# A change to a kernel

A Trainium2 kernel in Tile. Each change is traced through the code before it is run; then its result is given, and at the end why.

## The reference

~~~python
import numpy as np
import jax
import jax.numpy as jnp
def _softmax(x, axis=-1):
    return jax.nn.softmax(x, axis=axis)
def _gelu(x):
    return jax.nn.gelu(x, approximate=True)
def _silu(x):
    return jax.nn.silu(x)
def _sigmoid(x):
    return jax.nn.sigmoid(x)
def _layernorm(x, axis=-1, eps=1e-5):
    m = jnp.mean(x, axis=axis, keepdims=True)
    v = jnp.var(x, axis=axis, keepdims=True)
    return (x - m) / jnp.sqrt(v + eps)
def _scatter_add(tgt, idx, src, axis=0):
    return tgt.at[idx].add(src)
def _segment_sum(src, seg, n):
    return jax.ops.segment_sum(src, seg, n)
kernel_name = 'mk_conv_preact_d2_conv_nhwc384_e00607'
def setup_inputs(seed: int = 0):
    np.random.seed(seed)
    _w = jnp.asarray
    def _rec_inputs():
        import jax
        import jax.numpy as jnp
        _gk = jax.random.key(seed)
        x = -0.000357 + 1 * jax.random.normal(jax.random.fold_in(_gk, 1), (16, 56, 56, 384), jnp.float32)
        return x
    x = _rec_inputs()
    def _L0_conv_setup():
        import math
        import jax, jax.numpy as jnp
        import numpy as np
        WINDOW = 7
        N_HEAD = 12
        DIM_HEAD = 32
        DIM = 384
        SHIFT = True
        BATCH, H, W = (16, 56, 56)
        def _create_mask(ws, d, upper_lower, left_right):
            m = np.zeros((ws * ws, ws * ws), dtype=np.float32)
            if upper_lower:
                m[-d * ws:, :-d * ws] = 1
                m[:-d * ws, -d * ws:] = 1
            if left_right:
                m = m.reshape(ws, ws, ws, ws)
                m[:, -d:, :, :-d] = float('-inf')
                m[:, :-d, :, -d:] = float('-inf')
                m = m.reshape(ws * ws, ws * ws)
            return m
        _D = WINDOW // 2
        UL_MASK = jnp.asarray(_create_mask(WINDOW, _D, True, False) > 0)
        LR_MASK = jnp.asarray(_create_mask(WINDOW, _D, False, True) > 0)
        def _pos_index():
            idx = np.stack(np.meshgrid(np.arange(WINDOW), np.arange(WINDOW), indexing='ij'), -1).reshape(-1, 2)
            dist = idx[None, :, :] - idx[:, None, :] + (WINDOW - 1)
            return jnp.asarray(dist[..., 0] * (2 * WINDOW - 1) + dist[..., 1])
        POS = _pos_index()
        key = jax.random.key(seed)
        k1, k2, k3, k4, k5 = jax.random.split(key, 5)
        scale = 1.0 / math.sqrt(DIM)
        return {'x': jax.random.normal(k1, (BATCH, H, W, DIM), dtype=jnp.float32), 'w_qkv': jax.random.normal(k2, (3 * N_HEAD * DIM_HEAD, DIM), dtype=jnp.float32) * scale, 'w_out': jax.random.normal(k3, (DIM, N_HEAD * DIM_HEAD), dtype=jnp.float32) * scale, 'b_out': jax.random.normal(k4, (DIM,), dtype=jnp.float32) * 0.01, 'rel_pos_table': jax.random.normal(k5, ((2 * WINDOW - 1) ** 2, N_HEAD), dtype=jnp.float32) * 0.02}
    _L0_conv_all = _L0_conv_setup()
    _L0_conv_in = {k: v for k, v in _L0_conv_all.items() if k in ('w_qkv', 'w_out', 'b_out', 'rel_pos_table', )}
    del _L0_conv_all
    def _L1_conv_setup():
        import jax, jax.numpy as jnp
        import numpy as np
        from jax import lax
        key = jax.random.key(seed)
        k1, k2 = jax.random.split(key)
        x = jax.random.normal(k1, (16, 112, 112, 384), dtype=jnp.float32)
        w = jax.random.normal(k2, (3, 3, 384, 1), dtype=jnp.float32)
        return {'x': x, 'w': w}
    _L1_conv_all = _L1_conv_setup()
    _L1_conv_in = {k: v for k, v in _L1_conv_all.items() if k in ('w', )}
    del _L1_conv_all
    return {
        "x": x,
        "L0_conv_w_qkv": _L0_conv_in["w_qkv"],
        "L0_conv_w_out": _L0_conv_in["w_out"],
        "L0_conv_b_out": _L0_conv_in["b_out"],
        "L0_conv_rel_pos_table": _L0_conv_in["rel_pos_table"],
        "L1_conv_w": _L1_conv_in["w"],
    }
def reference(x, L0_conv_w_qkv, L0_conv_w_out, L0_conv_b_out, L0_conv_rel_pos_table, L1_conv_w):
    import jax
    import jax.numpy as jnp
    def _L0_conv_ref(x, w_qkv, w_out, b_out, rel_pos_table):
        import math
        import jax, jax.numpy as jnp
        import numpy as np
        WINDOW = 7
        N_HEAD = 12
        DIM_HEAD = 32
        DIM = 384
        SHIFT = True
        BATCH, H, W = (16, 56, 56)
        def _create_mask(ws, d, upper_lower, left_right):
            m = np.zeros((ws * ws, ws * ws), dtype=np.float32)
            if upper_lower:
                m[-d * ws:, :-d * ws] = 1
                m[:-d * ws, -d * ws:] = 1
            if left_right:
                m = m.reshape(ws, ws, ws, ws)
                m[:, -d:, :, :-d] = float('-inf')
                m[:, :-d, :, -d:] = float('-inf')
                m = m.reshape(ws * ws, ws * ws)
            return m
        _D = WINDOW // 2
        UL_MASK = jnp.asarray(_create_mask(WINDOW, _D, True, False) > 0)
        LR_MASK = jnp.asarray(_create_mask(WINDOW, _D, False, True) > 0)
        def _pos_index():
            idx = np.stack(np.meshgrid(np.arange(WINDOW), np.arange(WINDOW), indexing='ij'), -1).reshape(-1, 2)
            dist = idx[None, :, :] - idx[:, None, :] + (WINDOW - 1)
            return jnp.asarray(dist[..., 0] * (2 * WINDOW - 1) + dist[..., 1])
        POS = _pos_index()
        b, height, width, _ = x.shape
        hs, ws = (height // WINDOW, width // WINDOW)
        roll = -(WINDOW // 2)
        if SHIFT:
            x = jnp.roll(x, (roll, roll), axis=(1, 2))
        qkv = x @ w_qkv.T
        q, k, v = jnp.split(qkv, 3, axis=-1)
        def resh(t):
            t = t.reshape(b, hs, WINDOW, ws, WINDOW, N_HEAD, DIM_HEAD)
            return t.transpose(0, 5, 1, 3, 2, 4, 6).reshape(b, N_HEAD, hs * ws, WINDOW * WINDOW, DIM_HEAD)
        q, k, v = (resh(q), resh(k), resh(v))
        score = jnp.einsum('bhwqd,bhwkd->bhwqk', q, k) / math.sqrt(DIM_HEAD)
        rel = rel_pos_table[POS]
        score = score + rel.transpose(2, 0, 1)[None, :, None]
        if SHIFT:
            score = score.at[:, :, -ws:].set(jnp.where(UL_MASK, -jnp.inf, score[:, :, -ws:]))
            score = score.at[:, :, ws - 1::ws].set(jnp.where(LR_MASK, -jnp.inf, score[:, :, ws - 1::ws]))
        attn = jax.nn.softmax(score, axis=-1)
        out = jnp.einsum('bhwqk,bhwkd->bhwqd', attn, v)
        out = out.reshape(b, N_HEAD, hs, ws, WINDOW, WINDOW, DIM_HEAD)
        out = out.transpose(0, 2, 4, 3, 5, 1, 6).reshape(b, height, width, N_HEAD * DIM_HEAD)
        out = out @ w_out.T + b_out
        if SHIFT:
            out = jnp.roll(out, (-roll, -roll), axis=(1, 2))
        return out
    def _L1_conv_ref(x, w):
        import jax, jax.numpy as jnp
        import numpy as np
        from jax import lax
        kh, kw, C, mult = w.shape
        w_clip = jnp.clip(w, -1.0, 1.0)
        binary_kernel = w_clip + lax.stop_gradient(jnp.sign(w_clip) - w_clip)
        k = binary_kernel.reshape(kh, kw, 1, C * mult)
        out = lax.conv_general_dilated(x, k, window_strides=(1, 1), padding='SAME', rhs_dilation=(1, 1), dimension_numbers=('NHWC', 'HWIO', 'NHWC'), feature_group_count=C)
        return out
    def _gn(v, G=32, eps=1e-5):
        B_, H_, W_, C_ = v.shape
        g = v.reshape(B_, H_, W_, G, C_ // G)
        m = jnp.mean(g, axis=(1, 2, 4), keepdims=True)
        s = jnp.var(g, axis=(1, 2, 4), keepdims=True)
        return ((g - m) / jnp.sqrt(s + eps)).reshape(v.shape)
    def _ln_c(v, eps=1e-6):
        m = jnp.mean(v, axis=-1, keepdims=True)
        s = jnp.var(v, axis=-1, keepdims=True)
        return (v - m) / jnp.sqrt(s + eps)
    def _ln_t(v, eps=1e-5):
        m = jnp.mean(v, axis=-1, keepdims=True)
        s = jnp.var(v, axis=-1, keepdims=True)
        return (v - m) / jnp.sqrt(s + eps)
    def _to_tokens(v):
        B_, H_, W_, C_ = v.shape
        return v.reshape(B_, H_ * W_, C_)
    def _from_tokens(t, like):
        return t.reshape(like.shape)
    x = x + _L0_conv_ref(_gn(x), L0_conv_w_qkv, L0_conv_w_out, L0_conv_b_out, L0_conv_rel_pos_table)
    x = x + _L1_conv_ref(_gn(x), L1_conv_w)
    return x
~~~

## The kernel

This version passes the check below.

~~~python
import math
from contextlib import ExitStack
import concourse.bass as bass
import concourse.tile as tile
from concourse import mybir
from concourse.masks import make_identity
from concourse._compat import with_exitstack
F32 = mybir.dt.float32
AF = mybir.ActivationFunctionType
ALU = mybir.AluOpType
AX = mybir.AxisListType
WIN = 7
SHIFT = WIN // 2
GROUPS = 32
EPS = 1e-5
NEG = -1.0e30
def group_blocks(nch, gsize, P=128):
    n = nch // P
    return [
        (k, m)
        for m in range(n)
        for k in range(n)
        if (k * P) // gsize <= ((m + 1) * P - 1) // gsize and (m * P) // gsize <= ((k + 1) * P - 1) // gsize
    ]
@with_exitstack
def kernel_body(
    ctx: ExitStack,
    tc: tile.TileContext,
    x: bass.AP,
    w_qkv: bass.AP,
    w_out: bass.AP,
    b_out: bass.AP,
    rel_table: bass.AP,
    w_dw: bass.AP,
    gmat: bass.AP,
    wmask: bass.AP,
    out: bass.AP,
):
    nc = tc.nc
    P = 128
    B, H, W, C = x.shape
    NH = rel_table.shape[1]
    D = C // NH
    NC = C // P
    HPC = P // D
    T = WIN * WIN
    NS = H // WIN
    NW = W // WIN
    ST = WIN * W
    UW = 4
    UPS = NW // UW
    NU = NS * UPS
    HT = 64
    BR = 8
    NB = H // BR
    BT = BR * W
    R = W + SHIFT
    LT = 2 * W
    LB = BR // 2
    LG = 2
    QSCALE = 1.0 / math.sqrt(D)
    REL = 2 * WIN - 1
    blocks = group_blocks(C, C // GROUPS)
    const = ctx.enter_context(tc.tile_pool(name="const", bufs=1))
    io = ctx.enter_context(tc.tile_pool(name="io", bufs=4))
    two = ctx.enter_context(tc.tile_pool(name="two", bufs=2))
    vpool = ctx.enter_context(tc.tile_pool(name="v", bufs=7))
    ptpool = ctx.enter_context(tc.tile_pool(name="pt", bufs=4))
    hpool = ctx.enter_context(tc.tile_pool(name="hp", bufs=6))
    small = ctx.enter_context(tc.tile_pool(name="small", bufs=2))
    ps_s = ctx.enter_context(tc.tile_pool(name="ps_s", bufs=1, space=bass.MemoryType.PSUM))
    ps = ctx.enter_context(tc.tile_pool(name="ps", bufs=4, space=bass.MemoryType.PSUM))
    def bank(name):
        return ps.tile([P, 512], F32, tag="mm", name=name)
    ident = const.tile([P, P], F32, tag="ident", name="ident")
    make_identity(nc, ident)
    gm_sb = const.tile([P, len(blocks), P], F32, tag="gm", name="gm_sb")
    nc.scalar.dma_start(gm_sb, gmat)
    bo_sb = const.tile([P, NC], F32, tag="bo", name="bo_sb")
    for c in range(NC):
        nc.scalar.dma_start(bo_sb[:, c : c + 1], b_out[c * P : (c + 1) * P].unsqueeze(1))
    power = const.tile([P, NC], F32, tag="power", name="power")
    nc.gpsimd.memset(power, -0.5)
    wq_t = const.tile([P, NC, 3 * C], F32, tag="wq", name="wq_t")
    wo_t = const.tile([P, NC, C], F32, tag="wo", name="wo_t")
    dw_t = const.tile([P, NC, 9], F32, tag="dw", name="dw_t")
    bias = const.tile([P, 2, NH, 2, T], F32, tag="bias", name="bias")
    xes = [const.tile([P, NC, R, R], F32, tag=f"xe{n}", name=f"xe{n}") for n in range(2)]
    xn = const.tile([P, NC, NW, HT], F32, tag="xn", name="xn")
    qk = const.tile([P, 2 * NC, ST + HT - T], F32, tag="qk", name="qk")
    nc.gpsimd.memset(xn, 0.0)
    nc.gpsimd.memset(qk[:, :, ST:], 0.0)
    es = [const.tile([P, NH, 2, HT], F32, tag=f"e{n}", name=f"e{n}") for n in range(2)]
    for e in es:
        nc.gpsimd.memset(e, 0.0)
    def load_weights():
        for dst, src in ((wq_t, w_qkv), (wo_t, w_out)):
            for r in range(src.shape[0] // P):
                wl = io.tile([P, LG, C], F32, tag="io", name="wl")
                nc.scalar.dma_start(wl[:, 0, :], src[r * P : (r + 1) * P, :])
                pw = bank("pw")
                for c in range(NC):
                    nc.tensor.transpose(pw[:, c * P : (c + 1) * P], wl[:, 0, c * P : (c + 1) * P], ident)
                nc.vector.tensor_copy(
                    dst[:, :, r * P : (r + 1) * P], pw[:, : NC * P].rearrange("p (c q) -> p c q", c=NC)
                )
    def load_depthwise():
        wl = [io.tile([P, LG, C], F32, tag="io", name=f"dwl{n}")[:9, 0, :] for n in range(3)]
        nc.scalar.dma_start(wl[0], w_dw.rearrange("a b c o -> (a b) (c o)"))
        nc.vector.tensor_scalar(wl[1], wl[0], -1.0, 1.0, ALU.max, ALU.min)
        nc.vector.tensor_scalar(wl[0], wl[1], 0.0, None, ALU.is_gt)
        nc.vector.tensor_scalar(wl[2], wl[1], 0.0, None, ALU.is_lt)
        nc.vector.tensor_tensor(wl[0], wl[0], wl[2], ALU.subtract)
        nc.vector.tensor_tensor(wl[0], wl[0], wl[1], ALU.subtract)
        nc.vector.tensor_tensor(wl[0], wl[0], wl[1], ALU.add)
        pw = bank("pdw")
        for c in range(NC):
            nc.tensor.transpose(pw[:, c * 9 : (c + 1) * 9], wl[0][:, c * P : (c + 1) * P], ident[:9, :9])
        nc.vector.tensor_copy(dw_t, pw[:, : NC * 9].rearrange("p (c t) -> p c t", c=NC))
    def load_bias():
        rel = io.tile([P, LG * C], F32, tag="io", name="rel")[:, : T * NH]
        nc.gpsimd.memset(rel, 0.0)
        flat = rel.rearrange("q (a n) -> q a n", a=WIN)
        for q in range(T):
            qr, qc = divmod(q, WIN)
            first = (WIN - 1 - qr) * REL + (WIN - 1 - qc)
            row = rel_table[first : first + 1, :]
            src = bass.AP(
                tensor=row.tensor,
                offset=row.offset,
                ap=[[NH, 1], [REL * NH, WIN], [1, WIN * NH]],
            )
            (nc.gpsimd if q % 2 else nc.scalar).dma_start(flat[q : q + 1], src)
        nc.gpsimd.dma_start(flat[HT : HT + T], flat[0:T])
        mask = io.tile([P, LG * C], F32, tag="io", name="mask")[:, : 2 * T].rearrange("q (v k) -> q v k", v=2)
        nc.gpsimd.memset(mask, 0.0)
        for w in range(2):
            nc.gpsimd.dma_start(mask[w * HT : w * HT + T], wmask[0:T, :, 0:T])
        rel_n = rel.rearrange("q (k j i) -> q i j k", j=NC, i=HPC)
        for v in range(2):
            for w in range(2):
                for i in range(HPC):
                    nc.vector.tensor_tensor(
                        bias[:, v, i * NC : (i + 1) * NC, w, :],
                        rel_n[:, i],
                        mask[:, v].unsqueeze(1).to_broadcast([P, NC, T]),
                        ALU.add,
                    )
    stats, coefs, parts = {}, {}, {}
    def over_group(rhs):
        acc = bank("pg")
        for m in range(NC):
            ks = [(n, k) for n, (k, mm) in enumerate(blocks) if mm == m]
            for n, k in ks:
                nc.tensor.matmul(
                    acc[:, m : m + 1], gm_sb[:, n, :], rhs(k), start=(n == ks[0][0]), stop=(n == ks[-1][0])
                )
        return acc
    def norm_mean(key):
        st = stats.pop(key)
        name = "%d_%d" % key
        mv = small.tile([P, NC, 2], F32, tag="mv", name=f"mv{name}")
        for c in range(NC):
            nc.vector.bn_aggr(mv[:, c, :], st[:, c].rearrange("p s k -> p (s k)"))
        pm = over_group(lambda k: mv[:, k, 0:1])
        mean = small.tile([P, NC], F32, tag="mean", name=f"mean{name}")
        nc.vector.tensor_copy(mean, pm[:, :NC])
        dev = small.tile([P, NC], F32, tag="dev", name=f"dev{name}")
        nc.vector.tensor_tensor(dev, mv[:, :, 0], mean, ALU.subtract)
        nc.vector.tensor_tensor(dev, dev, dev, ALU.mult)
        nc.vector.tensor_tensor(dev, dev, mv[:, :, 1], ALU.add)
        parts[key] = (mean, dev)
    def norm_scale(key):
        mean, dev = parts.pop(key)
        name = "%d_%d" % key
        pv = over_group(lambda k: dev[:, k : k + 1])
        var = small.tile([P, NC], F32, tag="var", name=f"var{name}")
        nc.vector.tensor_scalar(var, pv[:, :NC], EPS, None, ALU.add)
        coef = small.tile([P, 2, NC], F32, tag="coef", name=f"coef{name}", bufs=4)
        nc.gpsimd.tensor_tensor(coef[:, 0, :], var, power, ALU.pow)
        nc.vector.scalar_tensor_tensor(coef[:, 1, :], mean, -1.0, coef[:, 0, :], ALU.mult, ALU.mult)
        coefs[key] = coef
    fetched = {}
    def fetch(b, k):
        rows = x[b].rearrange("h w c -> (h w) c")
        n = LG * LT
        for g in range(LB // LG):
            at = (k * (LB // LG) + g) * n
            xl = io.tile([P, LG, C], F32, tag="io", name=f"xl_{b}_{k}_{g}")
            nc.sync.dma_start(xl[:LT], rows[at : at + n, :].rearrange("(t p) c -> p t c", p=LT))
            fetched[b, k, g] = xl
    def load(b, k, c):
        xe = xes[b % 2]
        if (0, b) not in stats:
            stats[0, b] = small.tile([P, NC, NB, 6], F32, tag="st0", name=f"st0_{b}")
        pt = bank(f"pl_{b}_{k}_{c}")
        for t in range(LB):
            g, r = divmod(t, LG)
            nc.tensor.transpose(
                pt[:, t * LT : (t + 1) * LT], fetched[b, k, g][:LT, r, c * P : (c + 1) * P], ident[:LT, :LT]
            )
        view = xe[:, c, k * BR : (k + 1) * BR, 0:W]
        nc.scalar.copy(view, pt[:, :BT].rearrange("p (h w) -> p h w", w=W))
        nc.vector.bn_stats(stats[0, b][:, c, k, :], view)
        if k == NB - 1:
            nc.gpsimd.tensor_copy(xe[:, c, 0:H, W:R], xe[:, c, 0:H, 0:SHIFT])
            nc.gpsimd.tensor_copy(xe[:, c, H:R, :], xe[:, c, 0:SHIFT, :])
    vs, ots, pts = {}, {}, {}
    def normalize(s):
        b, r = divmod(s, NS)
        coef = coefs[0, b]
        r0 = r * WIN + SHIFT
        for c in range(NC):
            nc.scalar.activation(
                xn[:, c, :, :T].rearrange("p w (r c) -> p w r c", r=WIN),
                xes[b % 2][:, c, r0 : r0 + WIN, SHIFT : SHIFT + W].rearrange("p r (w c) -> p w r c", c=WIN),
                AF.Identity,
                bias=coef[:, 1, c : c + 1],
                scale=coef[:, 0, c : c + 1],
            )
    def query_key(s, m):
        pq = bank(f"pq_{s}_{m}")
        for c in range(NC):
            nc.tensor.matmul(
                pq[:, :ST].rearrange("p (w t) -> p w t", t=T),
                wq_t[:, c, m * P : (m + 1) * P],
                xn[:, c, :, :T],
                start=(c == 0),
                stop=(c == NC - 1),
            )
        nc.scalar.copy(qk[:, m, :ST], pq[:, :ST])
    def value(s, n):
        pv = bank(f"pv_{s}_{n}")
        for c in range(NC):
            nc.tensor.matmul(
                pv[:, :C],
                xn[:, c, 2 * n : 2 * n + 2].rearrange("p w t -> p (w t)"),
                wq_t[:, c, 2 * C : 3 * C],
                start=(c == 0),
                stop=(c == NC - 1),
            )
        v = vpool.tile([P, C], F32, tag="v", name=f"v_{s}_{n}")
        nc.scalar.copy(v, pv[:, :C])
        vs[UPS * s + n // 2, n % 2] = v
    def softmax(u):
        s, n = divmod(u, UPS)
        pp = ps_s.tile([P, HPC, 512], F32, tag="s", name=f"ps_{u}")
        for j in range(NC):
            for w in range(2):
                for r in range(2):
                    for i in range(HPC):
                        part = slice(i * D, (i + 1) * D)
                        q0 = (n * UW + 2 * r + w) * T
                        k0 = (2 * j + w) * T
                        nc.tensor.matmul(
                            pp[r * HT : (r + 1) * HT, i, k0 : k0 + T],
                            qk[part, j, q0 : q0 + HT],
                            qk[part, NC + j, q0 : q0 + T],
                            start=True,
                            stop=True,
                        )
        n = NC * 2 * T
        t = two.tile([P, HPC * n], F32, tag="t", name=f"t_{u}", bufs=1)
        nc.vector.scalar_tensor_tensor(
            t.rearrange("q (i n) -> q i n", i=HPC),
            pp[:, :, :n],
            QSCALE,
            bias[:, int(s % NS == NS - 1)].rearrange("q (i j) w k -> q i (j w k)", i=HPC),
            ALU.mult,
            ALU.add,
        )
        tr = t.rearrange("q (n k) -> q n k", k=T)
        top = small.tile([P, 2 * NH], F32, tag="top", name=f"top_{u}")
        nc.vector.tensor_reduce(top, tr, AX.X, ALU.max)
        nc.vector.tensor_tensor(tr, tr, top.unsqueeze(2).to_broadcast([P, 2 * NH, T]), ALU.subtract)
        e = es[u % 2].rearrange("q h w k -> q (h w) k")[:, :, :T]
        nc.scalar.activation(e, tr, AF.Exp)
        total = small.tile([P, 2 * NH], F32, tag="total", name=f"total_{u}")
        nc.vector.tensor_reduce(total, e, AX.X, ALU.add)
        inv = small.tile([P, 2 * NH], F32, tag="inv", name=f"inv_{u}")
        nc.vector.reciprocal(inv, total)
        nc.vector.tensor_tensor(e, e, inv.unsqueeze(2).to_broadcast([P, 2 * NH, T]), ALU.mult)
    def transpose(u, j):
        pp = bank(f"pp_{u}_{j}")
        for i in range(HPC):
            nc.tensor.transpose(
                pp[:, i * P : (i + 1) * P], es[u % 2][:, i * NC + j].rearrange("q w k -> q (w k)"), ident
            )
        pt = ptpool.tile([P, HPC * 2, HT], F32, tag="pt", name=f"pt_{u}_{j}")
        nc.scalar.copy(pt[:, :, :T], pp.rearrange("k (n q) -> k n q", q=HT)[:, :, :T])
        pts[u, j] = pt
    def attend(u):
        s, n = divmod(u, UPS)
        if n == 0:
            ots[s] = two.tile([P, NC, ST], F32, tag="ot", name=f"ot_{s}")
        po = [bank(f"po_{u}_{w}") for w in range(2)]
        for j in range(NC):
            pt = pts.pop((u, j))
            for r in range(2):
                for i in range(HPC):
                    for w in range(2):
                        h = HPC * j + i
                        keys = slice(w * HT, w * HT + T)
                        nc.tensor.matmul(
                            po[w][i * D : (i + 1) * D, (2 * j + r) * T : (2 * j + r + 1) * T],
                            vs[u, r][keys, h * D : (h + 1) * D],
                            pt[keys, 2 * i + r, :T],
                            start=True,
                            stop=True,
                        )
        ot = ots[s][:, :, n * UW * T : (n + 1) * UW * T].rearrange("p j (r w q) -> p j r w q", r=2, w=2)
        for w in range(2):
            nc.scalar.copy(
                ot[:, :, :, w, :], po[w][:, : NC * 2 * T].rearrange("p (j r q) -> p j r q", j=NC, r=2)
            )
    def project(s, m):
        b, r = divmod(s, NS)
        if (1, b) not in stats:
            stats[1, b] = small.tile([P, NC, NS, 6], F32, tag="st1", name=f"st1_{b}")
        r0 = r * WIN + SHIFT
        py = bank(f"py_{s}_{m}")
        for c in range(NC):
            nc.tensor.matmul(
                py[:, :ST].rearrange("p (r w c) -> p r w c", w=NW, c=WIN),
                wo_t[:, c, m * P : (m + 1) * P],
                ots[s][:, c, :].rearrange("p (w r c) -> p r w c", r=WIN, c=WIN),
                start=(c == 0),
                stop=(c == NC - 1),
            )
        view = xes[b % 2][:, m, r0 : r0 + WIN, SHIFT : SHIFT + W]
        nc.vector.scalar_tensor_tensor(
            view, py[:, :ST].rearrange("p (r w) -> p r w", w=W), bo_sb[:, m : m + 1], view, ALU.add, ALU.add
        )
        nc.vector.bn_stats(stats[1, b][:, m, r, :], view)
    def unroll(b):
        xe = xes[b % 2]
        for c in range(NC):
            nc.gpsimd.tensor_copy(xe[:, c, SHIFT:R, 0:SHIFT], xe[:, c, SHIFT:R, W:R])
            nc.gpsimd.tensor_copy(xe[:, c, 0:SHIFT, 0:W], xe[:, c, H:R, 0:W])
    padded = {}
    def pad(b, k):
        coef = coefs[1, b]
        for c in range(NC):
            hp = hpool.tile([P, BR + 2, W + 2], F32, tag="hp", name=f"hp_{b}_{k}_{c}")
            nc.gpsimd.memset(hp[:, :, 0 : W + 2 : W + 1], 0.0)
            lo, hi = 0, BR + 2
            if k == 0:
                lo = 1
                nc.gpsimd.memset(hp[:, 0, :], 0.0)
            if k == NB - 1:
                hi = BR + 1
                nc.gpsimd.memset(hp[:, BR + 1, :], 0.0)
            nc.scalar.activation(
                hp[:, lo:hi, 1 : W + 1],
                xes[b % 2][:, c, k * BR - 1 + lo : k * BR - 1 + hi, 0:W],
                AF.Identity,
                bias=coef[:, 1, c : c + 1],
                scale=coef[:, 0, c : c + 1],
            )
            padded[b, k, c] = hp
    def depthwise(b, k, c):
        hp = padded.pop((b, k, c))
        acc = xes[b % 2][:, c, k * BR : (k + 1) * BR, 0:W]
        for t in range(9):
            dy, dx = divmod(t, 3)
            nc.vector.scalar_tensor_tensor(
                acc, hp[:, dy : dy + BR, dx : dx + W], dw_t[:, c, t : t + 1], acc, ALU.mult, ALU.add
            )
    def store(b, k, g):
        flat = xes[b % 2].rearrange("p c h w -> p c (h w)")
        rows = out[b].rearrange("(g t k) w c -> g k w t c", t=LG, k=2)
        xo = io.tile([P, LG, C], F32, tag="io", name=f"xo_{b}_{k}_{g}")
        for t in range(LG):
            po = bank(f"px_{b}_{k}_{g}_{t}")
            r = (k * BR + 2 * (g * LG + t)) * R
            for c in range(NC):
                nc.tensor.transpose(po[: R + W, c * P : (c + 1) * P], flat[:, c, r : r + R + W], ident)
            nc.scalar.copy(xo[: R + W, t, :], po[: R + W, :C])
        for q in range(2):
            nc.sync.dma_start(rows[k * (LB // LG) + g, q], xo[q * R : q * R + W])
    side = {}
    def at(when, f, *args):
        side.setdefault(int(when), []).append((when, f, args))
    def plan_conv(p, first, step):
        at(first, norm_mean, (1, p))
        at(first + 0.5, norm_scale, (1, p))
        at(first + 0.55, unroll, p)
        at(first + 0.6, pad, p, 0)
        for k in range(NB):
            for c in range(NC):
                when = first + 0.8 + step * (k + c / NC)
                if c == 0 and k + 1 < NB:
                    at(when - 0.01, pad, p, k + 1)
                at(when, depthwise, p, k, c)
            for g in range(LB // LG):
                at(first + 0.8 + step * (k + 1 + 0.5 * g) + 0.7, store, p, k, g)
    def plan_load(b, first, step):
        for k in range(NB):
            at(first + step * k - 0.5, fetch, b, k)
            for c in range(NC):
                at(first + step * (k + c / NC), load, b, k, c)
        last = first + step * NB
        at(last + 0.3, norm_mean, (0, b))
        at(last + 0.8, norm_scale, (0, b))
    def heavy(u):
        s, half = divmod(u, UPS)
        todo = []
        if half == 0:
            if s + 1 < B * NS:
                todo += [(query_key, (s + 1, m)) for m in range(2 * NC)]
            if s > 0:
                todo += [(project, (s - 1, m)) for m in range(NC if s % NS == 0 else 1)]
        else:
            if s + 1 < B * NS:
                todo += [(value, (s + 1, n)) for n in range(2 * UPS)]
            if s + 2 < B * NS:
                todo += [(normalize, (s + 2,))]
            if s > 0 and s % NS:
                todo += [(project, (s - 1, m)) for m in range(1, NC)]
        return todo
    def run(todo):
        for f, args in todo:
            f(*args)
    with tc.manual_schedule(engines={mybir.EngineType.PE}):
        load_weights()
        load_bias()
        load_depthwise()
        for b in range(1):
            fetch(b, 0)
            for k in range(NB):
                if k + 1 < NB:
                    fetch(b, k + 1)
                for c in range(NC):
                    load(b, k, c)
            norm_mean((0, b))
            norm_scale((0, b))
        normalize(0)
        run([(query_key, (0, m)) for m in range(2 * NC)])
        softmax(0)
        run([(value, (0, n)) for n in range(2 * UPS)])
        normalize(1)
        plan_load(1, 0.5, 1.0)
        for b in range(1, B):
            plan_conv(b - 1, NU * b + 1.2, 1.15)
            if b + 1 < B:
                plan_load(b + 1, NU * b + 4.6, 1.15)
        for u in range(B * NU):
            todo = heavy(u)
            light = [(w, f, a) for w, f, a in sorted(side.pop(u, []), key=lambda i: i[0])]
            if u + 1 < B * NU:
                softmax(u + 1)
            slots = len(todo)
            n = 0
            for i, (f, args) in enumerate(todo):
                f(*args)
                if i < NC:
                    transpose(u, i)
                elif i == NC:
                    attend(u)
                while light and light[0][0] - u <= (i + 1) / slots:
                    _, g, a = light.pop(0)
                    g(*a)
            for i in range(len(todo), NC + 1):
                if i < NC:
                    transpose(u, i)
                else:
                    attend(u)
            for _, g, a in light:
                g(*a)
        run([(project, (B * NS - 1, m)) for m in range(NC)])
        plan_conv(B - 1, B * NU, 1.0)
        for u in sorted(side):
            for _, g, a in sorted(side[u], key=lambda i: i[0]):
                g(*a)
_INS = ["x", "L0_conv_w_qkv", "L0_conv_w_out", "L0_conv_b_out", "L0_conv_rel_pos_table", "L1_conv_w"]
def kernel(**inputs):
    import numpy as _np
    import concourse.bacc as _bacc
    import concourse.tile as _tile
    from concourse import mybir as _mybir
    from concourse.bass_utils import run_bass_kernel_spmd as _run
    nc = _bacc.Bacc("TRN2", target_bir_lowering=False, num_devices=1)
    given = {name: _np.ascontiguousarray(inputs[name]) for name in _INS}
    C = given["x"].shape[3]
    gs = C // GROUPS
    ch = _np.arange(128)
    given["gmat"] = _np.stack(
        [
            ((k * 128 + ch[:, None]) // gs == (m * 128 + ch[None, :]) // gs) / _np.float32(gs)
            for k, m in group_blocks(C, gs)
        ],
        axis=1,
    ).astype(_np.float32)
    win, tok = _np.divmod(_np.arange(2 * WIN * WIN), WIN * WIN)
    low = tok >= (WIN - SHIFT) * WIN
    other = win[:, None] != win[None, :]
    given["wmask"] = _np.where(
        _np.stack([other, other | (low[:, None] != low[None, :])], axis=1), _np.float32(NEG), _np.float32(0)
    )
    arrays, args = {}, []
    for name, a in given.items():
        arrays[f"in_{name}_dram"] = a
        args.append(nc.dram_tensor(f"in_{name}_dram", a.shape, _mybir.dt.from_np(a.dtype), kind="ExternalInput").ap())
    shape = given["x"].shape
    args.append(nc.dram_tensor("out_0_dram", shape, F32, kind="ExternalOutput").ap())
    with _tile.TileContext(nc) as tc:
        kernel_body(tc, *args)
    r = _run(nc, [arrays], core_ids=[0])
    return r.results[0]["out_0_dram"]
~~~

## The check

Each version is built for the chip and then run in the instruction-level simulator with its race detector on. The run must end, and the outputs must be finite and agree with the reference within bounds. A version can fail by a data race, a semaphore race, a deadlock, NaN or inf, wrong values, a read of memory that it has not written, or a refusal by the build. The simulator fills memory that was never written with NaN and refuses most reads of bytes that still belong to an earlier tile. Tile gives a tile its slot at its first write; tiles of one tag take their slots in the order in which the code first writes them, while other ready work may be reordered; a deadlock over slots is found when the kernel is built.

## Change 1, to the kernel above

~~~diff
--- before.py
+++ after.py
@@ -51,22 +51,25 @@
     UPS = NW // UW
     NU = NS * UPS
     HT = 64
-    BR = 8
+    BR = 14
     NB = H // BR
-    BT = BR * W
     R = W + SHIFT
-    LT = 2 * W
-    LB = BR // 2
+    LT = ST // 4
+    OT = 2 * W
     LG = 2
     QSCALE = 1.0 / math.sqrt(D)
     REL = 2 * WIN - 1
     blocks = group_blocks(C, C // GROUPS)
     const = ctx.enter_context(tc.tile_pool(name="const", bufs=1))
-    io = ctx.enter_context(tc.tile_pool(name="io", bufs=4))
+    dram = ctx.enter_context(tc.tile_pool(name="dram", bufs=3, space=bass.MemoryType.DRAM))
+    xpool = ctx.enter_context(tc.tile_pool(name="x", bufs=12))
+    io = ctx.enter_context(tc.tile_pool(name="io", bufs=5))
     two = ctx.enter_context(tc.tile_pool(name="two", bufs=2))
     vpool = ctx.enter_context(tc.tile_pool(name="v", bufs=7))
     ptpool = ctx.enter_context(tc.tile_pool(name="pt", bufs=4))
-    hpool = ctx.enter_context(tc.tile_pool(name="hp", bufs=6))
+    bpool = ctx.enter_context(tc.tile_pool(name="xb", bufs=2))
+    opool = ctx.enter_context(tc.tile_pool(name="o", bufs=5))
+    hpool = ctx.enter_context(tc.tile_pool(name="hp", bufs=3))
     small = ctx.enter_context(tc.tile_pool(name="small", bufs=2))
     ps_s = ctx.enter_context(tc.tile_pool(name="ps_s", bufs=1, space=bass.MemoryType.PSUM))
     ps = ctx.enter_context(tc.tile_pool(name="ps", bufs=4, space=bass.MemoryType.PSUM))
@@ -85,7 +88,6 @@
     wo_t = const.tile([P, NC, C], F32, tag="wo", name="wo_t")
     dw_t = const.tile([P, NC, 9], F32, tag="dw", name="dw_t")
     bias = const.tile([P, 2, NH, 2, T], F32, tag="bias", name="bias")
-    xes = [const.tile([P, NC, R, R], F32, tag=f"xe{n}", name=f"xe{n}") for n in range(2)]
     xn = const.tile([P, NC, NW, HT], F32, tag="xn", name="xn")
     qk = const.tile([P, 2 * NC, ST + HT - T], F32, tag="qk", name="qk")
     nc.gpsimd.memset(xn, 0.0)
@@ -180,40 +182,53 @@
         nc.gpsimd.tensor_tensor(coef[:, 0, :], var, power, ALU.pow)
         nc.vector.scalar_tensor_tensor(coef[:, 1, :], mean, -1.0, coef[:, 0, :], ALU.mult, ALU.mult)
         coefs[key] = coef
-    fetched = {}
-    def fetch(b, k):
+    fetched, xs = {}, {}
+    def fetch(s):
+        b, r = divmod(s, NS)
         rows = x[b].rearrange("h w c -> (h w) c")
-        n = LG * LT
-        for g in range(LB // LG):
-            at = (k * (LB // LG) + g) * n
-            xl = io.tile([P, LG, C], F32, tag="io", name=f"xl_{b}_{k}_{g}")
-            nc.sync.dma_start(xl[:LT], rows[at : at + n, :].rearrange("(t p) c -> p t c", p=LT))
-            fetched[b, k, g] = xl
-    def load(b, k, c):
-        xe = xes[b % 2]
+        first = (r * WIN + SHIFT) * W
+        xl = [io.tile([P, LG, C], F32, tag="io", name=f"xl_{s}_{g}") for g in range(2)]
+        t = 0
+        while t < 2 * LG:
+            g, n = divmod(t, LG)
+            at = first + t * LT
+            if n == 0 and at + LG * LT <= H * W:
+                src = rows[at : at + LG * LT, :].rearrange("(t p) c -> p t c", p=LT)
+                nc.sync.dma_start(xl[g][:LT], src)
+                t += LG
+                continue
+            here = min(max(H * W - at, 0), LT)
+            if here:
+                nc.sync.dma_start(xl[g][:here, n], rows[at : at + here, :])
+            if here < LT:
+                back = max(at - H * W, 0)
+                nc.sync.dma_start(xl[g][here:LT, n], rows[back : back + LT - here, :])
+            t += 1
+        fetched[s] = xl
+    def load(s, c):
+        b, r = divmod(s, NS)
         if (0, b) not in stats:
-            stats[0, b] = small.tile([P, NC, NB, 6], F32, tag="st0", name=f"st0_{b}")
-        pt = bank(f"pl_{b}_{k}_{c}")
-        for t in range(LB):
-            g, r = divmod(t, LG)
+            stats[0, b] = small.tile([P, NC, NS, 6], F32, tag="st0", name=f"st0_{b}")
+        if c == 0:
+            xs[s] = xpool.tile([P, NC, WIN, R], F32, tag="x", name=f"x_{s}")
+        pt = bank(f"pl_{s}_{c}")
+        for t in range(2 * LG):
             nc.tensor.transpose(
-                pt[:, t * LT : (t + 1) * LT], fetched[b, k, g][:LT, r, c * P : (c + 1) * P], ident[:LT, :LT]
-            )
-        view = xe[:, c, k * BR : (k + 1) * BR, 0:W]
-        nc.scalar.copy(view, pt[:, :BT].rearrange("p (h w) -> p h w", w=W))
-        nc.vector.bn_stats(stats[0, b][:, c, k, :], view)
-        if k == NB - 1:
-            nc.gpsimd.tensor_copy(xe[:, c, 0:H, W:R], xe[:, c, 0:H, 0:SHIFT])
-            nc.gpsimd.tensor_copy(xe[:, c, H:R, :], xe[:, c, 0:SHIFT, :])
+                pt[:, t * LT : (t + 1) * LT],
+                fetched[s][t // LG][:LT, t % LG, c * P : (c + 1) * P],
+                ident[:LT, :LT],
+            )
+        view = xs[s][:, c, :, 0:W]
+        nc.scalar.copy(view, pt[:, :ST].rearrange("p (h w) -> p h w", w=W))
+        nc.vector.bn_stats(stats[0, b][:, c, r, :], view)
+        nc.gpsimd.tensor_copy(xs[s][:, c, :, W:R], xs[s][:, c, :, 0:SHIFT])
     vs, ots, pts = {}, {}, {}
     def normalize(s):
-        b, r = divmod(s, NS)
-        coef = coefs[0, b]
-        r0 = r * WIN + SHIFT
+        coef = coefs[0, s // NS]
         for c in range(NC):
             nc.scalar.activation(
                 xn[:, c, :, :T].rearrange("p w (r c) -> p w r c", r=WIN),
-                xes[b % 2][:, c, r0 : r0 + WIN, SHIFT : SHIFT + W].rearrange("p r (w c) -> p w r c", c=WIN),
+                xs[s][:, c, :, SHIFT:R].rearrange("p r (w c) -> p w r c", c=WIN),
                 AF.Identity,
                 bias=coef[:, 1, c : c + 1],
                 scale=coef[:, 0, c : c + 1],
@@ -317,7 +332,6 @@
         b, r = divmod(s, NS)
         if (1, b) not in stats:
             stats[1, b] = small.tile([P, NC, NS, 6], F32, tag="st1", name=f"st1_{b}")
-        r0 = r * WIN + SHIFT
         py = bank(f"py_{s}_{m}")
         for c in range(NC):
             nc.tensor.matmul(
@@ -327,79 +341,103 @@
                 start=(c == 0),
                 stop=(c == NC - 1),
             )
-        view = xes[b % 2][:, m, r0 : r0 + WIN, SHIFT : SHIFT + W]
+        view = xs[s][:, m, :, SHIFT:R]
         nc.vector.scalar_tensor_tensor(
             view, py[:, :ST].rearrange("p (r w) -> p r w", w=W), bo_sb[:, m : m + 1], view, ALU.add, ALU.add
         )
         nc.vector.bn_stats(stats[1, b][:, m, r, :], view)
-    def unroll(b):
-        xe = xes[b % 2]
-        for c in range(NC):
-            nc.gpsimd.tensor_copy(xe[:, c, SHIFT:R, 0:SHIFT], xe[:, c, SHIFT:R, W:R])
-            nc.gpsimd.tensor_copy(xe[:, c, 0:SHIFT, 0:W], xe[:, c, H:R, 0:W])
-    padded = {}
-    def pad(b, k):
+        if m == NC - 1:
+            if b not in mids:
+                mids[b] = dram.tile([P, NC, H, R], F32, tag="mid", name=f"mid_{b}")
+            xt = xs.pop(s)
+            r0 = r * WIN + SHIFT
+            n = min(WIN, H - r0)
+            nc.gpsimd.dma_start(mids[b][:, :, r0 : r0 + n, :], xt[:, :, 0:n, :])
+            if n < WIN:
+                nc.gpsimd.dma_start(mids[b][:, :, 0 : WIN - n, :], xt[:, :, n:WIN, :])
+    mids, bands, outs, centers = {}, {}, {}, {}
+    def center(b):
         coef = coefs[1, b]
-        for c in range(NC):
-            hp = hpool.tile([P, BR + 2, W + 2], F32, tag="hp", name=f"hp_{b}_{k}_{c}")
-            nc.gpsimd.memset(hp[:, :, 0 : W + 2 : W + 1], 0.0)
-            lo, hi = 0, BR + 2
-            if k == 0:
-                lo = 1
-                nc.gpsimd.memset(hp[:, 0, :], 0.0)
-            if k == NB - 1:
-                hi = BR + 1
-                nc.gpsimd.memset(hp[:, BR + 1, :], 0.0)
-            nc.scalar.activation(
-                hp[:, lo:hi, 1 : W + 1],
-                xes[b % 2][:, c, k * BR - 1 + lo : k * BR - 1 + hi, 0:W],
-                AF.Identity,
-                bias=coef[:, 1, c : c + 1],
-                scale=coef[:, 0, c : c + 1],
-            )
-            padded[b, k, c] = hp
+        cen = small.tile([P, 2, NC], F32, tag="cen", name=f"cen_{b}")
+        nc.vector.tensor_tensor(cen, coef, dw_t[:, :, 4].unsqueeze(1).to_broadcast([P, 2, NC]), ALU.mult)
+        nc.vector.tensor_scalar(cen[:, 0, :], cen[:, 0, :], 1.0, None, ALU.add)
+        centers[b] = cen
+    def band(b, k, c):
+        lo, hi = max(k * BR - 1, 0), min((k + 1) * BR + 1, H)
+        at = lo - (k * BR - 1)
+        xb = bpool.tile([P, BR + 2, R], F32, tag="xb", name=f"xb_{b}_{k}_{c}")
+        rows = xb[:, at : at + hi - lo, :]
+        nc.sync.dma_start(rows, mids[b][:, c, lo:hi, :])
+        nc.gpsimd.tensor_copy(rows[:, :, 0:SHIFT], rows[:, :, W:R])
+        bands[b, k, c] = (xb, rows, at, hi - lo)
     def depthwise(b, k, c):
-        hp = padded.pop((b, k, c))
-        acc = xes[b % 2][:, c, k * BR : (k + 1) * BR, 0:W]
+        coef, cen = coefs[1, b], centers[b]
+        xb, rows, at, n = bands.pop((b, k, c))
+        hp = hpool.tile([P, BR + 2, W + 2], F32, tag="hp", name=f"hp_{b}_{k}_{c}")
+        nc.gpsimd.memset(hp[:, :, 0 : W + 2 : W + 1], 0.0)
+        if k == 0:
+            nc.gpsimd.memset(hp[:, 0, :], 0.0)
+        if k == NB - 1:
+            nc.gpsimd.memset(hp[:, BR + 1, :], 0.0)
+        nc.scalar.activation(
+            hp[:, at : at + n, 1 : W + 1],
+            rows[:, :, 0:W],
+            AF.Identity,
+            bias=coef[:, 1, c : c + 1],
+            scale=coef[:, 0, c : c + 1],
+        )
+        acc = opool.tile([P, BR, W], F32, tag="o", name=f"o_{b}_{k}_{c}")
+        nc.scalar.activation(
+            acc,
+            xb[:, 1 : BR + 1, 0:W],
+            AF.Identity,
+            bias=cen[:, 1, c : c + 1],
+            scale=cen[:, 0, c : c + 1],
+        )
         for t in range(9):
+            if t == 4:
+                continue
             dy, dx = divmod(t, 3)
             nc.vector.scalar_tensor_tensor(
                 acc, hp[:, dy : dy + BR, dx : dx + W], dw_t[:, c, t : t + 1], acc, ALU.mult, ALU.add
             )
+        outs[b, k, c] = acc
     def store(b, k, g):
-        flat = xes[b % 2].rearrange("p c h w -> p c (h w)")
-        rows = out[b].rearrange("(g t k) w c -> g k w t c", t=LG, k=2)
+        todo = range(g * LG, min((g + 1) * LG, BR * W // OT))
+        flat = [outs[b, k, c].rearrange("p h w -> p (h w)") for c in range(NC)]
         xo = io.tile([P, LG, C], F32, tag="io", name=f"xo_{b}_{k}_{g}")
-        for t in range(LG):
-            po = bank(f"px_{b}_{k}_{g}_{t}")
-            r = (k * BR + 2 * (g * LG + t)) * R
+        for n, t in enumerate(todo):
+            po = bank(f"px_{b}_{k}_{t}")
             for c in range(NC):
-                nc.tensor.transpose(po[: R + W, c * P : (c + 1) * P], flat[:, c, r : r + R + W], ident)
-            nc.scalar.copy(xo[: R + W, t, :], po[: R + W, :C])
-        for q in range(2):
-            nc.sync.dma_start(rows[k * (LB // LG) + g, q], xo[q * R : q * R + W])
+                nc.tensor.transpose(po[:OT, c * P : (c + 1) * P], flat[c][:, t * OT : (t + 1) * OT], ident)
+            nc.scalar.copy(xo[:OT, n, :], po[:OT, :C])
+        n = len(todo)
+        first = k * BR * W + g * LG * OT
+        rows = out[b].rearrange("h w c -> (h w) c")[first : first + n * OT, :]
+        nc.sync.dma_start(rows.rearrange("(t p) c -> p t c", p=OT), xo[:OT, :n])
     side = {}
     def at(when, f, *args):
         side.setdefault(int(when), []).append((when, f, args))
     def plan_conv(p, first, step):
         at(first, norm_mean, (1, p))
         at(first + 0.5, norm_scale, (1, p))
-        at(first + 0.55, unroll, p)
-        at(first + 0.6, pad, p, 0)
+        at(first + 0.6, center, p)
+        for n in range(NB * NC):
+            k, c = divmod(n, NC)
+            when = first + 0.8 + step * n
+            at(when - min(step, 1.2), band, p, k, c)
+            at(when, depthwise, p, k, c)
         for k in range(NB):
+            tiles = -(-BR * W // OT // LG)
+            for g in range(tiles):
+                at(first + 0.8 + step * NC * (k + 1 + 0.7 * g / tiles) + 0.1, store, p, k, g)
+    def plan_load(b, first, step):
+        for r in range(NS):
+            s = b * NS + r
+            at(first + step * r - 0.7, fetch, s)
             for c in range(NC):
-                when = first + 0.8 + step * (k + c / NC)
-                if c == 0 and k + 1 < NB:
-                    at(when - 0.01, pad, p, k + 1)
-                at(when, depthwise, p, k, c)
-            for g in range(LB // LG):
-                at(first + 0.8 + step * (k + 1 + 0.5 * g) + 0.7, store, p, k, g)
-    def plan_load(b, first, step):
-        for k in range(NB):
-            at(first + step * k - 0.5, fetch, b, k)
-            for c in range(NC):
-                at(first + step * (k + c / NC), load, b, k, c)
-        last = first + step * NB
+                at(first + step * (r + c / NC), load, s, c)
+        last = first + step * NS
         at(last + 0.3, norm_mean, (0, b))
         at(last + 0.8, norm_scale, (0, b))
     def heavy(u):
@@ -425,25 +463,22 @@
         load_weights()
         load_bias()
         load_depthwise()
-        for b in range(1):
-            fetch(b, 0)
-            for k in range(NB):
-                if k + 1 < NB:
-                    fetch(b, k + 1)
-                for c in range(NC):
-                    load(b, k, c)
-            norm_mean((0, b))
-            norm_scale((0, b))
+        fetch(0)
+        for s in range(NS):
+            if s + 1 < NS:
+                fetch(s + 1)
+            for c in range(NC):
+                load(s, c)
+        norm_mean((0, 0))
+        norm_scale((0, 0))
         normalize(0)
         run([(query_key, (0, m)) for m in range(2 * NC)])
         softmax(0)
         run([(value, (0, n)) for n in range(2 * UPS)])
         normalize(1)
-        plan_load(1, 0.5, 1.0)
         for b in range(1, B):
-            plan_conv(b - 1, NU * b + 1.2, 1.15)
-            if b + 1 < B:
-                plan_load(b + 1, NU * b + 4.6, 1.15)
+            plan_load(b, NU * (b - 1) + 1.5, 1.3)
+            plan_conv(b - 1, NU * b + 1.2, 1.33 if b < B - 1 else 1.1)
         for u in range(B * NU):
             todo = heavy(u)
             light = [(w, f, a) for w, f, a in sorted(side.pop(u, []), key=lambda i: i[0])]
~~~

### Trace

1. The diff, in order:
- Constants: `BR = 14` gives NB = 4. `LT = ST // 4` = 98, `OT` = 112.
- Pools: new DRAM pool `dram` (3), `x` (12), `xb` (2), `o` (5). `io` goes from 4 to 5 and `hp` from 6 to 3. `xes` is removed.
- `fetch(s)`/`load(s, c)`: per stripe s, tags `io`, `x`, `st0` (now NS chunks), one `mm` bank each.
- `normalize` and `project` use `xs[s]`. `project` with m == 2 DMAs the stripe into `mids[b]`.
- `unroll`/`pad` are removed. `center`, `band` and a new `depthwise` are added (tags `cen`, `xb`, `hp`, `o`).
- `store` transposes 112-token tiles of `outs`.
- `plan_conv`, `plan_load`, the prologue and the step values change.

2. Space. `const`: 512 + 3584 (7 group blocks) + 13824 + 4608 + 9408 + 6144 + 9768 + 12288 plus small ones is about 60.3 kB. `x` is 12·4956 = 59472, `io` 15360, `two` 14112, `v` 10752, `pt` 8192, `xb` 7552, `o` 15680, `hp` 11136, `small` about 3.3 kB. The total is about 205.9 kB against about 208 KiB, over 5 KiB free. PSUM is unchanged at 4 + 4 banks.

3. `fetch`. For r = 0, first = 168, and two full DMAs of 196 rows cover 392. For r = 6, first = 2520 and the end is 2912. For r = 7, first = 2912: t = 0 passes `at + LG * LT <= H * W` (3108 ≤ 3136). At t = 2, here = 28, then rows 0:70 go to partitions 28:98. At t = 3, here = 0, back = 70, rows 70:168. That is image rows 52..55 and 0..2, with every byte the transposes read written.

4. `load`. Four 98-column transposes fill 392 columns of one bank. The copy writes columns 0:56 and GpSimd fills 56:59, SBUF only. bn_stats sees 392 elements in 8 equal chunks. `xs[s][:, c, :, SHIFT:R]` is the rolled row, so `normalize` keeps its meaning.

5. Do the `x` slots run out? Stripe (b, r) is loaded at 16(b-1) + 1.5 + 1.3r. The stripe 12 earlier ends its `project` at 16(b-1) + 2r − 5. For r = 7 that is 10.6 against 9. The free slot always comes first in PE order.

6. Do the `io` slots stall PE? Two stripes hold 4 tiles during the 0.27 unit between fetch(s+1) and load(s, 2). Stores are 0.7 unit apart, so one `xo` takes the fifth. `-(-BR * W // OT // LG)` = 4 groups, with a final group of one tile, matching `min((g + 1) * LG, 7)`.

7. `o` with 5 buffers: 3 tiles of band k, plus c = 0 and c = 1 of k+1. The last store falls at 0.9 + step·(3(k+1) + 1.575), before c = 2 at 0.8 + step·(3(k+1) + 2). At the change of steps, store(13, 3, 3) is at 244.155 and depthwise(14, 0, 2) at 244.2. The order holds.

8. `center` yields scale 1 + a·w4 and bias b·w4, so skipping t = 4 is right algebraically. It is emitted at first + 0.6, after norm_scale at 0.5 and before the first depthwise at 0.8.

9. The DRAM round trip. `project` writes r0 = 7r + 3. For r = 7, n = 4, so rows 52:56 come from xt rows 0:4, and `mids[b][:, :, 0 : WIN - n, :]` puts rows 0..2 from xt rows 4:7. Rows 0..2 of every channel chunk are therefore written only inside `project(8b + 7, 2)`. Question: is every first band read emitted after that?

10. The first band of image 0 is planned by `plan_conv(0, 17.2, 1.33)`. For n = 0, when = 18.0 and `at(when - min(step, 1.2), band, p, k, c)` gives 16.8, so bucket u = 16. At u = 16, s = 8 and half = 0, so `heavy` returns 6 query_key items, then `project` of stripe 7 with m = 0, 1, 2 because `s % NS == 0`. Thus slots = 9 and project(7, 2) is index i = 8.

11. The light loop: `while light and light[0][0] - u <= (i + 1) / slots`. At i = 6, 7/9 = 0.778 is below 0.8. At i = 7, 8/9 = 0.889 passes, so `band(0, 0, 0)` is traced after project(7, 1) and before project(7, 2). The fetch of the next load, also planned near 16.8, does not move it past i = 8.

12. What does that band read? k = 0 gives lo = 0, hi = 15, at = 1: `nc.sync.dma_start(rows, mids[b][:, c, lo:hi, :])` takes mid rows 0..14 of chunk 0. Stripes 0 and 1 wrote rows 3..16 (their last projects are at u = 3 and 5). Rows 0..2 have no writer so far in the trace. Tile orders the band's read against earlier accesses only; the later write of rows 0..2 becomes a write-after-read that waits for this band. So the dependency runs the wrong way on every schedule, and nothing orders the read behind the write.

13. For image 0 these bytes were never written. They pass to xb rows 1..3, through the GpSimd column copy, then both activations, into output rows at the top of channels 0..127. The next band, c = 1, is at 16.8 + 1.33 = 18.13, after project(7, 2), and is sound. Later images repeat the fault for c = 0.

14. Is image 15 also hit? `plan_conv(15, 256, 1.0)` has its first band at 255.8, bucket 255, while project(127, m) runs after the loop. But `plan_conv(15, 256, 1.0)` is itself called after those `project` calls, so there the band follows the write of rows 0..2.

15. Remaining places. `hp` edges: columns 0 and 57, row 0 for k = 0 and row 15 for k = 3 are memset; the activation covers the rest. `acc` reads xb rows 1..14, always inside the loaded rows. Store rows k·784 + g·224 are right. The `mid` pool holds two live tiles.

16. Weighing: space, slots and indices close. The certain fault is the early `band(0, 0, 0)`, reading `mid_0` rows 0..2 before any write is traced. It should be met as a read of never-written DRAM; if the simulator lets the copy through, it shows as NaN. The former is forecast as met first.

Verdict before the run: it reads memory that it has not written, or goes out of bounds (chance of passing: 4 in 100).

### Result

The version produced NaN or inf.

~~~text
NonfiniteError: mid_0_1407 has 22656 nan elements, 20%
~~~

## Trying a fix

Steps 10 to 13 found this fault. The first band reads 128·15·59 = 113280 elements of `mid_0`; its unwritten rows 0..2 are 128·3·59 = 22656, the message's 20%. The repair must place every image's first `band` after `project(8b + 7, 2)`, image 15 included.

~~~diff
--- before.py
+++ after.py
@@ -426,5 +426,5 @@
             k, c = divmod(n, NC)
             when = first + 0.8 + step * n
-            at(when - min(step, 1.2), band, p, k, c)
+            at(max(when - min(step, 1.2), first), band, p, k, c)
             at(when, depthwise, p, k, c)
         for k in range(NB):
~~~

The first band moves to 17.2 for image 0, after u = 16 has emitted stripe 7's projections, and to 256 for image 15, after the final `project` calls. Its depthwise still follows 0.8 later, and the two `xb` slots suffice because band 1 comes at first + 0.93 or later. No later band moves. The `x`, `io` and `o` counts are unchanged. What remains is a fault in later images that the early NaN hid; rows, edges and store indices recount correctly. Chance of passing: 88 in 100.

The patched version passed the check.

The run confirms that the moved read yields finite, agreeing outputs in the simulator; the patched version was not run on a chip. The patch cures the order and keeps the change, giving up only some lead of each first band's DMA over its `depthwise`. The forecast's "first + 0.93 or later" is false for images 14 and 15, where band 1 comes at first + 0.8; the two `xb` slots still suffice. No other place needs mending.

## Why change 1 failed

The rule that decides the case is that a read waits only for writes traced before it; a write traced later waits for the read. It comes from the way Tile tracks dependencies, while the NaN fill is the simulator's. Before the change the image stayed in `xes`, and `unroll` and `pad` were planned at first + 0.55 and first + 0.6, after every `project` of that image. A chip would be harmed too: the DMA would fetch whatever DRAM held, and the top output rows of channels 0..127 would be wrong (not run).

The trace in hindsight. Steps 9 to 12 decided it. Step 13 is false in "Later images repeat the fault for c = 0" as far as images 14 and 15 go: image 14 uses step 1.1, so its band is at 242.0 − 1.1 = 240.9. In unit 240, 8/9 is below 0.9, so it is released only after project(119, 2) and is sound. Step 6 is false in "Stores are 0.7 unit apart" for images 14 and 15: the spacing is 0.525 times the step, so 0.58 and 0.53 there, when no `fetch` remains to need an `io` slot. Step 5's formula for the end of `project` is one unit late at r = 3, where all three chunks come in the first half because `s % NS == 0`; the slot is free earlier, so its conclusion stands. Step 16 is false in "The former is forecast as met first": the check reported NaN in `mid_0`, the alternative that the step also named. The pass of the patched version settles the doubts on space and on the `x`, `io` and `o` slots for the simulator, since the patch leaves those lines alone.

To carry over. When a change places reads of a tile by planned times, in whatever memory the tile lies, check that each read is emitted after every partial write that it must see, wrapped rows included, for each step value used.
